# A change to a kernel

A Trainium2 kernel in Tile for eight cores. Each change is traced through the code before it is run; then its result is given, and at the end why.

## The inputs

From the reference program:

~~~python
kernel_name = 'mk_macaron_d1_jaxref_r4_59a0f5'
~~~

The reference program's inputs, by name, type and shape, before any split over the cores:

~~~text
L0_attn_x: bfloat16 [8, 1024, 256]
L0_attn_W: bfloat16 [256, 256]
L0_attn_k_norm_w: bfloat16 [16]
L0_attn_o_norm_w: bfloat16 [256]
L0_attn_o_norm_b: bfloat16 [256]
L0_attn_eta_raw: bfloat16 [16]
L0_attn_lam_logit: bfloat16 [16]
L0_ffn_wf: bfloat16 [256, 256]
L0_ffn_uf: bfloat16 [256, 256]
L0_ffn_bf: bfloat16 [256]
L0_ffn_wi: bfloat16 [256, 256]
L0_ffn_ui: bfloat16 [256, 256]
L0_ffn_bi: bfloat16 [256]
L0_ffn_wc: bfloat16 [256, 256]
L0_ffn_uc: bfloat16 [256, 256]
L0_ffn_bc: bfloat16 [256]
L0_ffn_wo: bfloat16 [256, 256]
L0_ffn_uo: bfloat16 [256, 256]
L0_ffn_bo: bfloat16 [256]
L0_ffn_in_c: bfloat16 [256]
~~~

## The kernel

This version passes the check below.

~~~python
import numpy as np
import ml_dtypes
import concourse.bass as bass
import concourse.tile as tile
from concourse import mybir
from concourse.libnrt import PhysicalAddress, get_dma_mask_from_physical, logical_to_physical_core_id
BF = mybir.dt.bfloat16
F32 = mybir.dt.float32
I32 = mybir.dt.int32
ALU = mybir.AluOpType
ACTF = mybir.ActivationFunctionType
GROUPS = [list(range(8))]
EPS_RMS = float(np.finfo(np.float32).eps)
def input_shard_spec():
    return {"L0_attn_x": (None, ("core_a", "core_b", "hbm"), None)}
def _consts():
    p = np.arange(128)
    bf, f, s, o = {}, {}, {}, {}
    bf["ident"] = np.eye(128)
    bf["neg"] = -np.eye(128)
    bf["m8"] = p[:, None] // 16 == np.arange(8)[None, :]
    bf["i32"] = p[:, None] % 32 == np.arange(32)[None, :]
    bf["s0"] = p[:, None] % 32 - 16 == np.arange(16)[None, :]
    bf["aug"] = (p[:, None] == np.arange(128)[None, :]) & (p[:, None] % 32 >= 16)
    f["m8"] = p[:, None] // 16 == np.arange(8)[None, :]
    f["m4"] = p[:, None] // 32 == np.arange(4)[None, :]
    f["h4"] = (p[:, None] // 16) % 4 == np.arange(4)[None, :]
    h = np.arange(16)
    s["ohbh"] = p[None, :] % 16 == h[:, None]
    s["oh4"] = p[None, :] // 32 == h[:, None] % 4
    s["hq"] = h[:, None] // 4 == np.arange(4)[None, :]
    s["id16"] = np.eye(16)
    s["ones"] = np.ones((16, 128))
    m = np.arange(33)
    j = p % 32
    to = np.zeros((33, 16, 128))
    for i in range(16):
        to[:, i, :] = (32 - m[:, None] == 16 + i - j[None, :]) & (j[None, :] < 16)
    o["to"] = to.reshape(33, 2048)
    o["e1"] = 32 - m[:, None] == j[None, :] + 1
    o["e2"] = 32 - m[:, None] == 31 - j[None, :]
    return bf, f, s, o
def _pack(d, dt):
    offs, arrs, o = {}, [], 0
    for k, v in d.items():
        offs[k] = (o, v.shape[1])
        arrs.append(v.astype(np.float32))
        o += v.shape[1]
    return np.ascontiguousarray(np.concatenate(arrs, 1).astype(dt)), offs
class K:
    pass
def kernel(tc, ins, outs):
    with tc.sbuf_pool(name="pers", bufs=1) as pp:
        _body(tc, tc.nc, pp, ins, outs)
def _body(tc, nc, pp, ins, outs):
    V, S, P, G = nc.vector, nc.scalar, nc.tensor, nc.gpsimd
    mm = nc.tensor.matmul
    packs = [_pack(d, t) for d, t in zip(_consts(), (ml_dtypes.bfloat16, np.float32, np.float32, ml_dtypes.bfloat16))]
    drams = [nc.inline_tensor(a, name=f"cst{i}") for i, (a, _) in enumerate(packs)]
    bg_aug = nc.inline_tensor(np.ascontiguousarray(np.tile(_consts()[0]["aug"], (1, 48)).astype(ml_dtypes.bfloat16)), name="bg_aug")
    bg_zero = nc.inline_tensor(np.zeros((1, 8192), ml_dtypes.bfloat16), name="bg_zero")
    ctile = [pp.tile(list(packs[i][0].shape), (BF, F32, F32)[i], name=f"cst{i}") for i in range(3)]
    def C(i, k):
        o, n = packs[i][1][k]
        return ctile[i][:, o:o + n]
    def copy(eng, out, in_, scale=None):
        if eng is S:
            S.activation(out, in_, ACTF.Copy, **({} if scale is None else {"scale": scale}))
        elif scale is None:
            eng.tensor_copy(out, in_)
        else:
            eng.tensor_scalar(out, in_, scale, None, op0=ALU.mult)
    late = []
    ylast, op_ = [], [None]
    def after(a, b, sync=False):
        tc.add_manual_dep(a.ins, b.ins.name, mybir.DependencyInfo(mybir.DependencyClass.Sync if sync else mybir.DependencyClass.NoSync, mybir.DependencyReason.DATA), reason="order")
    alt = [0]
    def evac(out, in_):
        alt[0] ^= 1
        copy(S if alt[0] else V, out, in_)
    x0 = pp.tile([128, 8, 256], BF, name="x0")
    X1 = pp.tile([128, 8, 256], BF, name="X1")
    x1b = pp.tile([128, 8, 256], BF, name="x1b")
    wT = {k: pp.tile([128, 2, 256], BF, name=f"T_{k}") for k in
          ("wi", "wc", "wf", "ui", "uc", "uf", "wo", "uo", "W")}
    nat = {}
    ident = C(0, "ident")
    tb = K()
    c0 = pp.tile([128, 2], BF, name="c0")
    TU = pp.tile([128, 16, 16], BF, name="TU")
    TO = pp.tile([128, 16, 16], BF, name="TO")
    W1 = pp.tile([128, 16, 16], BF, name="W1")
    W2 = pp.tile([128, 16, 16], BF, name="W2")
    LAM = pp.tile([128, 4, 4, 16], BF, name="LAM")
    onw = pp.tile([128, 256], BF, name="onw")
    onb = pp.tile([128, 256], BF, name="onb")
    rhs16 = pp.tile([128, 16], BF, name="rhs16")
    mw4 = pp.tile([128, 4], F32, name="mw4")
    bbc = pp.tile([128, 16], F32, name="bbc")
    epsr = pp.tile([128, 1], F32, name="epsr")
    nhalf = pp.tile([128, 8], F32, name="nhalf")
    dummy = pp.tile([128, 1], F32, name="dummy")
    OTbs = [pp.tile([128, 8, 16, 64], BF, name=f"OTb{h}") for h in range(2)]
    Ktms = [pp.tile([128, 4, 64, 16], BF, name=f"Ktm{h}") for h in range(2)]
    Mbs = [pp.tile([128, 48, 4, 32], BF, name=f"Mb{h}") for h in range(2)]
    Eb = pp.tile([128, 28, 4, 32], BF, name="Eb")
    Sall = pp.tile([128, 8, 64], BF, name="Sall")
    aug = C(0, "aug").rearrange("p (a y) -> p a y", a=4)[:, :, 16:32]
    xr_ = ins["L0_attn_x"][:, :, :].rearrange("b p d -> p b d")
    IN = {"W": "L0_attn_W"}
    def src(k):
        return ins[IN.get(k, "L0_ffn_" + k)]
    def rstd(pool, mv, eps, name, pw=True):
        n = mv.shape[1]
        if pw:
            r = pool.tile([128, 2, n], F32, name=f"r_{name}")
            G.tensor_scalar(r[:, 0], mv[:, :, 1], eps, None, op0=ALU.add)
            G.tensor_tensor(r[:, 1], r[:, 0], nhalf[:, 0:n], op=ALU.pow)
            return r[:, 1]
        t = pool.tile([128, 6, n], F32, name=f"rt_{name}")
        v, y, a, h, p, r = (t[:, k] for k in range(6))
        V.tensor_scalar(v, mv[:, :, 1], eps, None, op0=ALU.add)
        V.tensor_scalar(y.bitcast(I32), v.bitcast(I32), -0.5, float(0x5F3759DF), op0=ALU.mult, op1=ALU.add)
        for k in range(2):
            dst = h if k == 0 else r
            src_ = y if k == 0 else h
            V.tensor_tensor(a, src_, src_, op=ALU.mult)
            V.tensor_tensor(a, a, v, op=ALU.mult)
            V.tensor_scalar(a, a, -0.5, 1.5, op0=ALU.mult, op1=ALU.add)
            V.tensor_tensor(dst, a, src_, op=ALU.mult)
        return r
    def stats(pool, srcs, name):
        n = len(srcs)
        st = pool.tile([128, n, 6], F32, name=f"st_{name}")
        mv = pool.tile([128, n, 2], F32, name=f"mv_{name}")
        for k, a in enumerate(srcs):
            V.bn_stats(st[:, k, :], a)
            V.bn_aggr(mv[:, k, :], st[:, k, :])
        return mv
    natp = tc.sbuf_pool(name="nat", bufs=1)
    np_ = natp.__enter__()
    oh = np_.tile(list(packs[3][0].shape), BF, name="oh")
    def OH(k):
        o, n = packs[3][1][k]
        return oh[:, o:o + n]
    def loadw(k, eng):
        nat[k] = np_.tile([128, 2, 256], BF, name=f"n_{k}")
        eng.dma_start(out=nat[k][:], in_=src(k)[:, :].rearrange("(mc p) i -> p mc i", p=128))
    warm = np_.tile([128, 512], BF, name="warm")
    V.memset(warm[:], 0.0)
    hd = np_.tile([16, 3], BF, name="hd")
    cin = np_.tile([128, 2], BF, name="cin")
    nc.sync.dma_start(out=x0[:, 0:2, :], in_=xr_[:, 0:2, :])
    S.dma_start(out=ctile[0][:], in_=drams[0][:, :])
    for k in ("wi", "ui", "wc", "uc"):
        loadw(k, nc.sync)
    for k in ("wf", "uf"):
        loadw(k, nc.sync)
    nc.sync.dma_start(out=x0[:, 2:8, :], in_=xr_[:, 2:8, :])
    for k in ("wo", "uo", "W"):
        loadw(k, nc.sync)
    V.memset(nhalf[:], -0.5)
    V.memset(epsr[:], EPS_RMS)
    for w, bnm in (("wi", "bi"), ("wc", "bc"), ("wf", "bf"), ("wo", "bo")):
        G.dma_start(out=wT[w][127:128, 1, :], in_=ins["L0_ffn_" + bnm][:].unsqueeze(0))
    with nc.allow_non_contiguous_dma(reason="tiny"):
        G.dma_start(out=cin[:], in_=ins["L0_ffn_in_c"][:].rearrange("(m p) -> p m", p=128))
        for k, nm in enumerate(("L0_attn_lam_logit", "L0_attn_eta_raw", "L0_attn_k_norm_w")):
            G.dma_start(out=hd[:, k:k + 1], in_=ins[nm][:].unsqueeze(1))
    G.dma_start(out=ctile[2][:], in_=drams[2][:, :])
    G.dma_start(out=oh[:], in_=drams[3][:, :])
    G.dma_start(out=ctile[1][:], in_=drams[1][:, :])
    G.dma_start(out=onw[:], in_=ins["L0_attn_o_norm_w"][:].partition_broadcast(128))
    last_in = G.dma_start(out=onb[:], in_=ins["L0_attn_o_norm_b"][:].partition_broadcast(128))
    def backgrounds():
        for c in range(8):
            G.memset(OTbs[0][:, c:c + 1].rearrange("p a b c -> p (a b c)").bitcast(F32), 0.0)
        for h in range(2):
            for c in range(4):
                G.memset(Ktms[h][:, c].rearrange("p b c -> p (b c)").bitcast(F32), 0.0)
        G.tensor_scalar(onw[:], onw[:], 2.0, None, op0=ALU.mult)
        G.tensor_scalar(onb[:], onb[:], 2.0, None, op0=ALU.mult)
        G.tensor_copy(Sall[:, 0, :].rearrange("p (g e) -> p g e", g=4), C(0, "s0").unsqueeze(1).to_broadcast([128, 4, 16]))
    for h in range(2):
        after(nc.sync.dma_start(out=Mbs[h][:].rearrange("p n a y -> p (n a y)"), in_=bg_aug[:, :]), last_in, True)
    nc.sync.dma_start(out=Eb[:].rearrange("p n a y -> p (n a y)"), in_=bg_aug[:, 0:28 * 128])
    nc.sync.dma_start(out=OTbs[1][:].rearrange("p a b c -> p (a b c)"), in_=bg_zero[:, :].flatten().partition_broadcast(128))
    def transpose_w(psp, k, eng, fold):
        ps = psp.tile([128, 512], F32, name="tp", tag="ps")
        for kc in range(2):
            for mc in range(2):
                o = ps[:, kc * 256 + mc * 128:kc * 256 + mc * 128 + 128]
                first = kc == 0 and mc == 0
                last = kc == 1 and mc == 1
                if fold:
                    mm(o, nat[k][:, mc, 255:256].to_broadcast([128, 128]), C(0, "neg"), start=first, stop=False)
                mm(o, nat[k][:, mc, kc * 128:kc * 128 + 128], ident, start=first and not fold, stop=last)
        if fold:
            copy(eng, wT[k][:, 0, :], ps[:, 0:256])
            copy(eng, wT[k][0:127, 1, :], ps[0:127, 256:512])
        else:
            copy(eng, wT[k][:].rearrange("p a b -> p (a b)"), ps[:])
    tbl = {}
    def tables_a(psp):
        t = np_.tile([16, 8], F32, name="hv")
        lam, oml, b = t[:, 0:1], t[:, 1:2], t[:, 3:4]
        S.activation(lam, hd[:, 0:1], ACTF.Sigmoid)
        S.activation(oml, hd[:, 0:1], ACTF.Sigmoid, scale=-1.0)
        S.activation(t[:, 2:3], hd[:, 1:2], ACTF.Tanh)
        G.tensor_tensor(b, oml, t[:, 2:3], op=ALU.mult)
        G.tensor_scalar(b, b, 1.0 / 16.0, None, op0=ALU.mult)
        G.tensor_tensor(t[:, 4:5], hd[:, 2:3], hd[:, 2:3], op=ALU.mult)
        Pd = np_.tile([16, 33], F32, name="Pd")
        sq = np_.tile([16, 6], F32, name="sq")
        G.memset(Pd[:, 32:33], 1.0)
        G.tensor_copy(Pd[:, 31:32], lam)
        G.tensor_copy(sq[:, 0:1], lam)
        for k in range(1, 6):
            G.tensor_tensor(sq[:, k:k + 1], sq[:, k - 1:k], sq[:, k - 1:k], op=ALU.mult)
            n = 1 << k
            w = min(n, 33 - n)
            G.tensor_scalar(Pd[:, 33 - n - w:33 - n], Pd[:, 33 - w:33], sq[:, k:k + 1], None, op0=ALU.mult)
        rh = np_.tile([16, 96], F32, name="rh")
        G.tensor_copy(rh[:, 0:16], C(2, "id16"))
        G.tensor_scalar(rh[:, 16:32], C(2, "id16"), b, None, op0=ALU.mult)
        G.tensor_scalar(rh[:, 32:48], C(2, "id16"), t[:, 4:5], None, op0=ALU.mult)
        G.tensor_scalar(rh[:, 48:63], Pd[:, 17:32], b, None, op0=ALU.mult)
        G.tensor_scalar(rh[:, 64:68], C(2, "hq"), Pd[:, 0:1], None, op0=ALU.mult)
        G.tensor_copy(rh[:, 63:64], t[:, 4:5])
        Vp = np_.tile([128, 31], BF, name="Vp")
        G.memset(Vp[:], 0.0)
        G.tensor_scalar(rhs16[:, 0:8], C(0, "m8"), 1.0 / 16.0, None, op0=ALU.mult)
        tbl.update(t=t, Pd=Pd, rh=rh, Vp=Vp)
    def tables_b(psp):
        t, Pd, rh, Vp = (tbl[k] for k in ("t", "Pd", "rh", "Vp"))
        ps = psp.tile([128, 512], F32, name="tp", tag="ps")
        mm(ps[0:33, 0:32], Pd[:], rh[:, 0:32], start=True, stop=True)
        mm(ps[:, 32:64], C(2, "ones"), rh[:, 16:48], start=True, stop=True)
        mm(ps[:, 64:80], C(2, "ohbh"), rh[:, 48:64], start=True, stop=True)
        mm(ps[:, 80:84], C(2, "oh4"), rh[:, 64:68], start=True, stop=True)
        PT = np_.tile([33, 32], BF, name="PT")
        hb = np_.tile([128, 52], F32, name="hb")
        V.tensor_copy(PT[:], ps[0:33, 0:32])
        V.tensor_copy(hb[:], ps[:, 32:84])
        w2row, vv, w2col, l32 = hb[:, 16:32], hb[:, 32:47], hb[:, 47:48], hb[:, 48:52]
        G.tensor_copy(bbc[:], hb[:, 0:16])
        ps2 = psp.tile([128, 512], F32, name="tp", tag="ps")
        for i in range(16):
            mm(ps2[:, i * 16:i * 16 + 16], OH("to")[:, i * 128:i * 128 + 128], PT[:, 16:32], start=True, stop=True)
        mm(ps2[:, 256:272], OH("e1"), PT[:, 0:16], start=True, stop=True)
        mm(ps2[:, 272:288], OH("e2"), PT[:, 16:32], start=True, stop=True)
        V.tensor_copy(TO[:], ps2[:, 0:256].rearrange("p (i h) -> p i h", i=16))
        e12 = np_.tile([128, 2, 16], F32, name="e12")
        V.tensor_copy(e12[:], ps2[:, 256:288].rearrange("p (a h) -> p a h", a=2))
        G.tensor_copy(Vp[:, 0:15], vv)
        for i in range(16):
            V.tensor_copy(TU[:, i, :], Vp[:, 15 - i:31 - i])
        G.tensor_copy(W1[:], e12[:, 0, :].unsqueeze(2).to_broadcast([128, 16, 16]))
        G.tensor_tensor(W2[:], e12[:, 1, :].unsqueeze(2).to_broadcast([128, 16, 16]),
                        w2row.unsqueeze(1).to_broadcast([128, 16, 16]), op=ALU.mult)
        for hq in range(4):
            G.tensor_scalar(LAM[:, hq], C(0, "i32")[:, 0:16].unsqueeze(1).to_broadcast([128, 4, 16]), l32[:, hq:hq + 1], None, op0=ALU.mult)
        G.tensor_scalar(rhs16[:, 8:16], C(0, "m8"), w2col, None, op0=ALU.mult)
        G.tensor_scalar(mw4[:], C(1, "h4"), w2col, None, op0=ALU.mult)
    XG = (("wi", "ui", 0), ("wf", "uf", 1), ("wc", "uc", 2))
    def ffn(ph, stages, early, hooks, finish):
        with tc.sbuf_pool(name=f"f{ph}", bufs=1) as sp, tc.sbuf_pool(name=f"g{ph}", bufs=2) as wk, \
                tc.psum_pool(name=f"pg{ph}", bufs=1) as pg, tc.psum_pool(name=f"ph{ph}", bufs=4) as php:
            xn = sp.tile([128, 8, 256], BF, name="xn")
            xT = sp.tile([128, 8, 2, 128], BF, name="xT")
            cfin = sp.tile([128, 2, 128], BF, name="cfin")
            V.memset(xn[:, :, 255:256], 1.0)
            def tr(b):
                ps = php.tile([128, 512], F32, name="tr", tag="ps")
                for kc in range(2):
                    mm(ps[:, kc * 128:kc * 128 + 128], xn[:, b, kc * 128:kc * 128 + 128], ident, start=True, stop=True)
                copy(S, xT[:, b].rearrange("p k q -> p (k q)"), ps[:, 0:256])
            def warmup(n, t, dep=None):
                wps = pg.tile([128, 512], F32, name="warm", tag="pc1")
                for k in range(n):
                    op = mm(wps[:], t[:, 0:128], t, start=True, stop=True)
                    if dep is not None:
                        after(op, dep)
            if ph == 1:
                warmup(6, warm[:])
            st = stages(xn, sp, php)
            next(st)
            if ph == 2:
                warmup(22, wT["W"][:].rearrange("p a b -> p (a b)"), ylast[0])
            if early is not None:
                early(php)
            next(st)
            tr(0)
            gc = []
            for s in range(2):
                g = wk.tile([128, 256], BF, name="gc", tag=f"gc{s}")
                V.tensor_copy(g[:, 128:256].rearrange("p (a b) -> p a b", a=2), c0[:].unsqueeze(2).to_broadcast([128, 2, 64]))
                gc.append(g)
            tr(1)
            next(st)
            hp = []
            def hpart(q):
                ps = php.tile([128, 512], F32, name="h", tag="ps")
                for e in range(2):
                    for kc in range(2):
                        mm(ps[:, e * 256:e * 256 + 256], xT[:, 2 * q + e, kc, :], wT["wo"][:, kc, :],
                           start=(e == 0 and kc == 0), stop=False)
                hp.append(ps)
            for t in range(8):
                for s in range(2):
                    pf = pg.tile([128, 256], F32, name="pf", tag=f"pf{s}")
                    pc = pg.tile([128, 128], F32, name="pc", tag=f"pc{s}")
                    def part(which, r):
                        for w, u, g in (XG[2], XG[0], XG[1]):
                            for mc in range(2):
                                o = pc[:, mc * 64:mc * 64 + 64] if g == 2 else pf[:, g * 128 + mc * 64:g * 128 + mc * 64 + 64]
                                for kc in range(2):
                                    st = which == 0 and g != 1 and mc == 0 and kc == 0
                                    en = which == 1 and g != 0 and mc == 1 and kc == 1
                                    mm(o, wT[(w, u)[which]][:, kc, mc * 128:mc * 128 + 128], r(kc), start=st, stop=en)
                    part(0, lambda kc: xT[:, t, kc, s * 64:s * 64 + 64])
                    part(1, lambda kc: gc[s][:, 128 + kc * 64:192 + kc * 64])
                    sg = wk.tile([128, 256], BF, name="sg", tag=f"sg{s}")
                    S.activation(gc[s][:, 0:128], pc[:], ACTF.Tanh)
                    S.activation(sg[:], pf[:], ACTF.Sigmoid)
                    pr = wk.tile([128, 256], BF, name="pr", tag=f"pr{s}")
                    V.tensor_tensor(pr[:], sg[:], gc[s][:], op=ALU.mult)
                    if t < 7:
                        g = wk.tile([128, 256], BF, name="gc", tag=f"gc{s}")
                        V.tensor_tensor(g[:, 128:256], pr[:, 0:128], pr[:, 128:256], op=ALU.add)
                        gc[s] = g
                    else:
                        V.tensor_tensor(cfin[:, :, s * 64:s * 64 + 64], pr[:, 0:128].rearrange("p (a b) -> p a b", a=2),
                                        pr[:, 128:256].rearrange("p (a b) -> p a b", a=2), op=ALU.add)
                if t + 2 < 8:
                    tr(t + 2)
                if t == 0:
                    for _ in st:
                        pass
                if t in hooks:
                    hooks[t](php)
                if t >= 6:
                    hpart(2 * t - 12)
                    hpart(2 * t - 11)
            for q in range(4):
                for kc in range(2):
                    mm(hp[q][:], cfin[:, kc, :], wT["uo"][:, kc, :].unsqueeze(1).to_broadcast([128, 2, 256]),
                       start=False, stop=(kc == 1))
                hh = wk.tile([128, 512], BF, name="hh", tag="hh")
                S.activation(hh[:], hp[q][:], ACTF.Tanh)
                finish(q, hh)
    def stages1(xn, sp, php):
        def prep(bs):
            n = f"l{bs[0]}"
            mv = stats(sp, [x0[:, b, :] for b in bs], n)
            r = rstd(sp, mv, 1e-5, n, bs[0] > 2)
            for k, b in enumerate(bs):
                V.tensor_scalar(xn[:, b, 0:255], x0[:, b, 0:255], mv[:, k, 0:1], r[:, k:k + 1], op0=ALU.subtract, op1=ALU.mult)
        prep([0, 1])
        yield
        yield
        prep([2, 3])
        yield
        prep([4, 5, 6, 7])
    def early(psp):
        for n, (k, fold) in enumerate((("wi", 1), ("ui", 0), ("wc", 1), ("uc", 0), ("wf", 1), ("uf", 0))):
            transpose_w(psp, k, V if k in ("ui", "uc") else S, fold)
        V.tensor_copy(c0[:], cin[:])
    def hook_x1b(psp):
        V.tensor_scalar(x1b[:], x0[:], 2.0, None, op0=ALU.mult)
    def hook(*fs):
        return lambda p: [f(p) for f in fs]
    hooks1 = {0: hook(tables_a, lambda p: backgrounds()), 1: lambda p: transpose_w(p, "wo", S, 1), 2: lambda p: transpose_w(p, "uo", S, 0),
              3: lambda p: transpose_w(p, "W", S, 0), 4: tables_b, 5: hook_x1b}
    def fin1(q, hh):
        o = slice(2 * q, 2 * q + 2)
        V.tensor_tensor(X1[:, o, :].rearrange("p a b -> p (a b)"), hh[:], x1b[:, o, :].rearrange("p a b -> p (a b)"), op=ALU.add)
    ffn(1, stages1, early, hooks1, fin1)
    S.activation(dummy[:], X1[:, 7, 0:1], ACTF.Sqrt, bias=epsr[:], scale=0.0)
    natp.__exit__(None, None, None)
    tailp = tc.sbuf_pool(name="tail", bufs=1)
    tl = tailp.__enter__()
    HT = tl.tile([128, 32, 128], BF, name="HT")
    pay = tl.tile([128, 8, 64], BF, name="pay")
    Er = tl.tile([128, 8, 64], BF, name="Er")
    Sin = tl.tile([128, 8, 64], BF, name="Sin")
    def masked(out, in_, m, eng=None):
        copy(eng or V, out, in_, m)
    def half(hb, sp, wk, ps_):
        bs = slice(4 * hb, 4 * hb + 4)
        n = f"{hb}"
        def T_(shape, name, tag=None, dt=BF):
            return sp.tile(shape, dt, name=name + n, tag=(tag or name) + n)
        def bank(name):
            return ps_.tile([128, 512], F32, name=name + n, tag="ps")
        OTb, Ktm, Mb = OTbs[hb], Ktms[hb], Mbs[hb]
        mv = stats(sp, [X1[:, 4 * hb + k, :] for k in range(4)], "a" + n)
        r = rstd(sp, mv, 4e-5, "a" + n)
        xn = T_([128, 4, 256], "axn")
        for k in range(4):
            V.tensor_scalar(xn[:, k, :], X1[:, 4 * hb + k, :], mv[:, k, 0:1], r[:, k:k + 1], op0=ALU.subtract, op1=ALU.mult)
        yield
        xT = T_([128, 4, 2, 128], "axT")
        sq = T_([128, 4, 2, 128], "asq", tag="asq")
        xps = []
        for k2 in range(2):
            ps = bank("xt")
            for k in range(2):
                for kc in range(2):
                    mm(ps[:, (k * 2 + kc) * 128:(k * 2 + kc) * 128 + 128], xn[:, 2 * k2 + k, kc * 128:kc * 128 + 128], ident, start=True, stop=True)
            S.activation(sq[:, 2 * k2:2 * k2 + 2].rearrange("p a b c -> p (a b c)"), ps[:], ACTF.Square)
            xps.append(ps)
        pss = bank("ss")
        for k in range(8):
            mm(pss[:, k * 16:k * 16 + 16], sq[:, k // 2, k % 2, :], rhs16[:], start=True, stop=True)
        sv = pss[:, 0:128].rearrange("p (k a h) -> p k a h", k=8, a=2)
        sk = T_([128, 8, 8], "sk", dt=F32)
        rk = T_([128, 64], "rk", dt=F32)
        S.activation(sk[:], sv[:, :, 0, :], ACTF.Sqrt, bias=epsr[:])
        if hb == 1:
            S.activation(dummy[:], sk[:, 0, 0:1], ACTF.Sigmoid)
        V.reciprocal(rk[:], sk[:].rearrange("p a b -> p (a b)"))
        kk = T_([128, 8, 8], "kk", dt=F32)
        S.activation(kk[:], sv[:, :, 1, :], ACTF.Copy)
        for k2 in range(2):
            copy(S, xT[:, 2 * k2:2 * k2 + 2].rearrange("p a b c -> p (a b c)"), xps[k2][:])
        kp = T_([128, 64, 16], "kp")
        kpf = kp[:].rearrange("p (b h) d -> p b (h d)", b=4)
        KT = T_([128, 8, 128], "KT")
        Db = T_([128, 64, 8, 16], "Db")
        KTm = Db[:].rearrange("p a b c -> p (a b c)")[:, 0:4096].rearrange("p (a k q) -> p a k q", a=4, k=8)
        for k2 in range(2):
            pr = slice(32 * k2, 32 * k2 + 32)
            V.tensor_tensor(kp[:, pr], xn[:, 2 * k2:2 * k2 + 2].rearrange("p b (h d) -> p (b h) d", d=16),
                            rk[:, pr].unsqueeze(2).to_broadcast([128, 32, 16]), op=ALU.mult)
            ps = bank("kt")
            for k in range(2):
                for kc in range(2):
                    mm(ps[:, (k * 2 + kc) * 128:(k * 2 + kc) * 128 + 128], kpf[:, 2 * k2 + k, kc * 128:kc * 128 + 128], ident, start=True, stop=True)
            copy(S, KT[:, 4 * k2:4 * k2 + 4].rearrange("p a b -> p (a b)"), ps[:])
        yield
        for a in range(4):
            masked(KTm[:, a], KT[:], mw4[:, a:a + 1], (V, V, S, V)[a])
        NG = T_([128, 32, 64], "NG")
        for g in range(2):
            gp = [bank("gr") for _ in range(2)]
            for a in range(4):
                for c in range(4):
                    for q in range(2):
                        s = slice(64 * q, 64 * q + 64)
                        mm(gp[q][32 * c:32 * c + 32, a * 128:a * 128 + 128], KT[s, 4 * g + a, 32 * c:32 * c + 32],
                           KTm[s, :, 4 * g + a, 32 * c:32 * c + 32], start=True, stop=True)
            for q in range(2):
                out = NG[:].rearrange("k i (g a q e) -> k g q a e i", g=2, a=4, q=2)[:, g, q]
                copy((S, V)[q], out, gp[q][:].rearrange("k (a e i) -> k a e i", a=4, e=4))
        yield
        T = T_([128, 16, 16, 4], "T", tag="KT")
        idv = ident.rearrange("k (a c h j) -> k a h c j", a=2, c=2, h=2)
        for ig in range(2):
            ps = bank("un")
            pv = ps[:].rearrange("p (i u j) -> p i u j", i=8, u=4)
            for k in range(8):
                for hf in range(2):
                    for c2 in range(2):
                        mm(pv[64 * c2:64 * c2 + 64, k, 2 * hf:2 * hf + 2], NG[:, 16 * hf + ig * 8 + k, :], idv[:, c2, hf], start=True, stop=True)
            V.tensor_tensor(T[:, ig * 8:ig * 8 + 8].rearrange("p i j u -> p i u j"), pv,
                            TU[:, ig * 8:ig * 8 + 8].unsqueeze(2).to_broadcast([128, 8, 4, 16]), op=ALU.mult)
        V.memset(T[:].rearrange("p i j u -> p (i j) u")[:, 0:256:17, :], 1.0)
        yield
        OT = T_([128, 16, 64], "OT", tag="asq")
        G.tensor_tensor(OT[:].rearrange("k i (b h) -> k i b h", b=4), NG[:, 16:32].rearrange("k i (b h) -> k i b h", b=4),
                        TO[:].unsqueeze(2).to_broadcast([128, 16, 4, 16]), op=ALU.mult)
        for c in range(4):
            nc.sync.dma_start(out=OTb[32 * c:32 * c + 16, 2 * c + 1], in_=OT[32 * c:32 * c + 16])
        R = T_([128, 64, 32], "R")
        Kt = T_([128, 64, 16], "Kt")
        w1 = W1[:].unsqueeze(1).to_broadcast([128, 4, 16, 16])
        w2 = W2[:].unsqueeze(1).to_broadcast([128, 4, 16, 16])
        kp4 = kp[:].rearrange("p (b h) d -> p b h d", b=4)
        G.tensor_tensor(R[:].rearrange("p (b h) e -> p b h e", b=4)[:, :, :, 0:16], kp4, w1, op=ALU.mult)
        late.append(G.tensor_tensor(Kt[:].rearrange("p (b h) d -> p b h d", b=4), kp4, w2, op=ALU.mult))
        for c in range(4):
            q = slice(32 * c, 32 * c + 32)
            nc.sync.dma_start(out=Ktm[q, c], in_=Kt[q])
        F = T_([128, 64], "F", dt=F32)
        G.tensor_copy(F[:].rearrange("p (a b) -> p a b", a=8), kk[:])
        for f in (rk, rk):
            G.tensor_tensor(F[:], F[:], f[:], op=ALU.mult)
        G.tensor_tensor(F[:].rearrange("p (b h) -> p b h", b=4), F[:].rearrange("p (b h) -> p b h", b=4),
                        bbc[:].unsqueeze(1).to_broadcast([128, 4, 16]), op=ALU.mult)
        G.tensor_scalar(F[:], F[:], 1.0, None, op0=ALU.add)
        for k2 in range(2):
            ps = bank("st")
            for k in range(2):
                for kc in range(2):
                    mm(ps[:, k * 256:k * 256 + 256], xT[:, 2 * k2 + k, kc, :], wT["W"][:, kc, :],
                       start=(k == 0 and kc == 0), stop=(k == 1 and kc == 1))
            copy(S, R[:, 32 * k2:32 * k2 + 32, 16:32], ps[:].rearrange("p (h d) -> p h d", d=16))
        yield
        for k in range(1, 15):
            ni, nj = 15 - k, k
            tmp = wk.tile([128, 256], BF, name="tmp", tag="tmp" + n)
            tv = tmp[:, 0:ni * nj * 4].rearrange("p (i j u) -> p i j u", i=ni, j=nj)
            V.tensor_tensor(tv, T[:, k + 1:16, k, :].unsqueeze(2).to_broadcast([128, ni, nj, 4]),
                            T[:, k, 0:k, :].unsqueeze(1).to_broadcast([128, ni, nj, 4]), op=ALU.mult)
            V.tensor_tensor(T[:, k + 1:16, 0:k, :], T[:, k + 1:16, 0:k, :], tv, op=ALU.add)
            yield
        tq = T_([128, 16, 2, 2, 16], "tq", tag="axn")
        Dd = T_([128, 64, 16], "Dd", tag="axT")
        for c1 in range(2):
            copy((S, V)[c1], tq[:, :, c1], T[:].rearrange("p i j (h c) -> p i c h j", c=2)[:, :, c1])
        for ig in range(2):
            ps = bank("bk")
            for k in range(8):
                for c2 in range(2):
                    s = slice(64 * c2, 64 * c2 + 64)
                    mm(ps[s, k * 64:k * 64 + 64], tq[s, ig * 8 + k].rearrange("p c h j -> p (c h j)"), ident[s, s], start=True, stop=True)
            copy(S, Dd[:, :, ig * 8:ig * 8 + 8].rearrange("p q i -> p i q"), ps[:].rearrange("p (i q) -> p i q", i=8))
        for u in range(8):
            masked(Db[:, :, u, :], Dd[:], C(1, "m8")[:, u:u + 1], (V, V, S, V, V, S, V, V)[u])
        yield
        H = T_([128, 64, 32], "H", tag="NG")
        HF = R
        MT = T_([128, 4, 16, 16], "MT", tag="kp")
        Zs, Vs = {}, {}
        Dl = Db[:].rearrange("k p u i -> k p (u i)")
        Ol = OTb[:].rearrange("k u i p -> k p (u i)")
        def apply(lhs, rhs, k):
            ps = bank("ap")
            for p in range(16):
                mm(ps[:, p * 32:p * 32 + 32], lhs[:, 16 * k + p], rhs(p), start=True, stop=True)
            return ps[:].rearrange("p (a b) -> p a b", b=32)
        def a1(k):
            z = apply(Dl, lambda p: R[:, 16 * k + p, :], k)
            Zs[k] = wk.tile([128, 16, 32], BF, name="Zs", tag="Zs" + n)
            copy(S, Zs[k][:], z)
        def a2(k):
            z = apply(Ol, lambda p: Zs[k][:, p, :], k)
            Vs[k] = wk.tile([128, 16, 32], BF, name="Vs", tag="Vs" + n)
            V.tensor_tensor(Vs[k][:], z, R[:, 16 * k:16 * k + 16, :], op=ALU.add)
        def a3(k):
            z = apply(Dl, lambda p: Vs[k][:, p, :], k)
            copy(S, H[:, 16 * k:16 * k + 16, :], z)
            G.tensor_tensor(HF[:, 16 * k:16 * k + 16, :], H[:, 16 * k:16 * k + 16, :],
                            F[:, 16 * k:16 * k + 16].unsqueeze(2).to_broadcast([128, 16, 32]), op=ALU.mult)
        tr_ps = {}
        def trans(k):
            if k % 2 == 0:
                tr_ps[0] = bank("tn")
                mm(tr_ps[0][:], ident, LAM[:].rearrange("p a b c -> p (a b c)").unsqueeze(1).to_broadcast([128, 2, 256]), start=True, stop=False)
            ps = tr_ps[0]
            for p in range(16):
                r, g = p % 4, (k % 2) * 4 + p // 4
                mm(ps[32 * r:32 * r + 32, g * 64:g * 64 + 64], H[:, 16 * k + p, :], Ktm[:, :, 16 * k + p, :],
                   start=False, stop=(k % 2 == 1 and p >= 12))
            if k % 2 == 1:
                g0 = (k // 2) * 8
                copy(V, MT[:, :, g0:g0 + 8, :], ps[:].rearrange("p (g c y) -> p c g y", g=8, c=4))
        a1(0)
        yield
        a1(1)
        yield
        for k in range(4):
            a2(k)
            yield
            if k + 2 < 4:
                a1(k + 2)
                yield
            a3(k)
            yield
            if k > 0:
                trans(k - 1)
                yield
        trans(3)
        yield
        for a in range(4):
            masked(Mb[:, :, a, 0:16], MT[:, 0:3].rearrange("p c g y -> p (c g) y"), C(1, "m4")[:, a:a + 1], (V, V, S, V)[a])
        Ml = Mb[:].rearrange("p n a y -> p n (a y)")
        Pc = [None]
        Pb = [None]
        PbT = Db[:].rearrange("p a b c -> p (a b c)").rearrange("p (c g a y) -> p c g a y", c=4, g=16, a=4)
        yield
        for c in range(3):
            ps = bank("ch")
            for g in range(16):
                mm(ps[:, g * 32:g * 32 + 32], Ml[:, c * 16 + g], C(0, "i32") if c == 0 else Pc[c][:, g, :], start=True, stop=True)
            pc = T_([128, 16, 64], f"P{c}", tag=("KT", "axn", "axT")[c])[:, :, 0:32]
            copy(S, pc, ps[:].rearrange("p (g y) -> p g y", g=16))
            Pc.append(pc)
            yield
        for a in range(4):
            masked(PbT[:, 2, :, a, :], Pc[3], C(1, "m4")[:, a:a + 1])
        ps = bank("py")
        for g in range(16):
            mm(ps[:, g * 16:g * 16 + 16], PbT[:, 2, g].rearrange("p a y -> p (a y)"), MT[:, 3, g, :], start=True, stop=True)
        copy(S if hb == 0 else V, pay[:, bs, :].rearrange("p b e -> p (b e)"), ps[:, 0:256])
        yield "pay"
        for g4 in range(4):
            ps = bank("ht")
            for k in range(4):
                g = g4 * 4 + k
                mm(ps[:, k * 128:k * 128 + 128], HF[:, 4 * g:4 * g + 4, :].rearrange("p a b -> p (a b)"), ident, start=True, stop=True)
            evac(HT[:, 16 * hb + 4 * g4:16 * hb + 4 * g4 + 4, :].rearrange("p g t -> p (g t)"), ps[:])
            yield
        for c in range(1, 4):
            if c < 3:
                for a in range(4):
                    masked(PbT[:, c - 1, :, a, :], Pc[c], C(1, "m4")[:, a:a + 1], (V, S, V, V)[a])
            ps = bank("hh")
            q = slice(32 * c, 32 * c + 32)
            for g in range(16):
                mm(ps[:, g * 32:g * 32 + 32], PbT[:, c - 1, g].rearrange("p a y -> p (a y)"), HT[:, 16 * hb + g, q], start=True, stop=True)
            evac(HT[:, 16 * hb:16 * hb + 16, q], ps[:].rearrange("p (g t) -> p g t", g=16))
            yield
    with tc.sbuf_pool(name="att", bufs=1) as sp, tc.sbuf_pool(name="atw", bufs=2) as wk, tc.psum_pool(name="aps0", bufs=4) as pa0, tc.psum_pool(name="aps1", bufs=4) as pa1:
        gens = [half(0, sp, wk, pa0), half(1, sp, wk, pa1)]
        for g in gens:
            while next(g) != "pay":
                pass
        cctx = tc.collective(replica_groups=GROUPS, shared_outs=[Er[:], Sin[:]], sems=2)
        cc = cctx.__enter__()
        inc = cc.remote_dma_broadcast_einops(Er[:], pay[:], remote_sem=cc.sems[0], rearrange="R p S f -> S p R f")
        cc.wait_inc(cc.sems[0], inc, acquire=[Er[:]])
        for b in range(8):
            op = G.tensor_tensor(x1b[:, b, :], X1[:, b, :], onb[:], op=ALU.add)
            after(op, late[0])
        for g in gens:
            for _ in g:
                pass
        for a in range(4):
            masked(Eb[:, :, a, 0:16], Er[:, 0:7, :].rearrange("p q (g y) -> p (q g) y", g=4), C(1, "m4")[:, a:a + 1])
        for q in range(7):
            ps = pa0.tile([128, 512], F32, name="pf", tag="ps")
            for g in range(4):
                mm(ps[:, g * 16:g * 16 + 16], Eb[:, q * 4 + g].rearrange("p a y -> p (a y)"), Sall[:, q, g * 16:g * 16 + 16], start=True, stop=True)
            copy(V, Sall[:, q + 1, :], ps[:, 0:64])
        inc = cc.remote_dma_broadcast_einops(Sin[:], Sall[:], remote_sem=cc.sems[1], rearrange="R p S f -> S p R f")
        cc.wait_inc(cc.sems[1], inc, acquire=[Sin[:]])
        cctx.__exit__(None, None, None)
    gatp = tc.sbuf_pool(name="gat", bufs=1)
    gp = gatp.__enter__()
    x2 = gp.tile([128, 8, 256], BF, name="x2")
    Sb = gp.tile([128, 32, 4, 16], BF, name="Sb")
    every = [gp.tile([128, 8, 512], BF, name=f"every{q}") for q in range(4)]
    for a in range(4):
        masked(Sb[:, :, a, :], Sin[:].rearrange("p b (g e) -> p (b g) e", g=4), C(1, "m4")[:, a:a + 1], (V, S)[a % 2])
    ypsum = {}
    def stages2(xn, sp, php):
        G2 = ([0, 1], [2, 3], [4, 5, 6, 7])
        yns = {}
        def pa(bs):
            n, b0 = len(bs), bs[0]
            yb = []
            for k in range(0, n, 2):
                ps = php.tile([128, 512], F32, name="y", tag="ps")
                for e in range(2):
                    for hq in range(4):
                        g = (b0 + k + e) * 4 + hq
                        op = mm(ps[:, e * 256 + hq * 64:e * 256 + hq * 64 + 64], HT[:, g, :], Sb[:, g].rearrange("p a e -> p (a e)"), start=True, stop=True)
                    yb.append(ps[:, e * 256:e * 256 + 256])
            op_[0] = op
            mv = stats(sp, yb, f"y{b0}")
            r = rstd(sp, mv, 1e-5, f"y{b0}")
            nm = sp.tile([128, n], F32, name=f"nm{b0}")
            V.scalar_tensor_tensor(nm[:], mv[:, :, 0], -1.0, r, op0=ALU.mult, op1=ALU.mult)
            yn = yns[b0] = sp.tile([128, n, 256], BF, name=f"yn{b0}")
            for k in range(n):
                S.activation(yn[:, k, :], yb[k], ACTF.Identity, bias=nm[:, k:k + 1], scale=r[:, k:k + 1])
        def pb(bs):
            n, b0 = len(bs), bs[0]
            yn = yns[b0]
            for k in range(0, n, 2):
                bsl = slice(b0 + k, b0 + k + 2)
                V.tensor_tensor(yn[:, k:k + 2], yn[:, k:k + 2], onw[:].unsqueeze(1).to_broadcast([128, 2, 256]), op=ALU.mult)
                V.tensor_tensor(x2[:, bsl, :], yn[:, k:k + 2], x1b[:, bsl, :], op=ALU.add)
            mv = stats(sp, [x2[:, b, :] for b in bs], f"z{b0}")
            r = rstd(sp, mv, 4e-5, f"z{b0}")
            for k, b in enumerate(bs):
                V.tensor_scalar(xn[:, b, 0:255], x2[:, b, 0:255], mv[:, k, 0:1], r[:, k:k + 1], op0=ALU.subtract, op1=ALU.mult)
        for g in G2:
            pa(g)
        ylast.append(op_[0])
        yield
        pb(G2[0])
        yield
        pb(G2[1])
        yield
        pb(G2[2])
    xo = x0
    def fin2(q, hh):
        o = slice(2 * q, 2 * q + 2)
        V.tensor_tensor(hh[:], hh[:], x2[:, o, :].rearrange("p a b -> p (a b)"), op=ALU.add)
        V.tensor_scalar(xo[:, o, :].rearrange("p a b -> p (a b)"), hh[:], 0.5, None, op0=ALU.mult)
    for q in range(4):
        for k in range(4):
            G.memset(every[q][:, 2 * k:2 * k + 2].rearrange("p r f -> p (r f)").bitcast(F32), 0.0)
    ffn(2, stages2, None, {}, fin2)
    xv = xo[:].rearrange("p (q e) d -> p q (e d)", q=4)
    with tc.collective(replica_groups=GROUPS, shared_outs=[e[:] for e in every], sems=4) as cc:
        for arm in tc.SwitchCoreId([mybir.EngineType.Pool], n=512):
            r = arm.logical % 8
            ps = arm.pa.phys
            p0 = logical_to_physical_core_id(arm.logical % 128 - r, arm.node_id_4, trn_type="TRN2")
            to, me = PhysicalAddress.from_phys(p0), PhysicalAddress.from_phys(ps)
            if r == 0:
                cc.wait_entry_barrier(synchronizes=[every[0][:]])
                continue
            reach = get_dma_mask_from_physical(ps % 128, p0 % 128)
            av = [e for e in range(16) if reach >> e & 1]
            mask = sum(1 << av[(4 * r + k) % len(av)] for k in range(4))
            for q in range(4):
                cc.remote_dma(every[q][:, r, :], xv[:, q], remote_sem=cc.sems[q], pid=to.pnc, routing_id=to.rid, dma_engine_mask=mask)
                for own in (0xffff, 0x0fff):
                    cc.remote_sem_update(cc.sems[q], pid=me.pnc, routing_id=me.rid, dma_engine_mask=own)
        for q in range(4):
            cc.wait_inc(cc.sems[q], 28, acquire=[every[q][:]])
    for q in range(4):
        ov = outs[0][2 * q:2 * q + 2, :, :].rearrange("b (r p) d -> p r b d", p=128)
        nc.sync.dma_start(out=ov[:, 0], in_=xv[:, q].rearrange("p (b d) -> p b d", b=2))
        for r in range(1, 8):
            (nc.sync, nc.scalar)[r % 2].dma_start(out=ov[:, r], in_=every[q][:, r, :].rearrange("p (b d) -> p b d", b=2))
    gatp.__exit__(None, None, None)
    tailp.__exit__(None, None, None)
~~~

## The check

Each version is built for the chip and then run in the instruction-level simulator with its race detector on. The run must end, and the outputs must be finite and agree with the reference within bounds. A version can fail by a data race, a semaphore race, a deadlock, NaN or inf, wrong values, a read of memory that it has not written, or a refusal by the build. The simulator fills memory that was never written with NaN and refuses most reads of bytes that still belong to an earlier tile. Tile gives a tile its slot at its first write; tiles of one tag take their slots in the order in which the code first writes them, while other ready work may be reordered; a deadlock over slots is found when the kernel is built.

## Change 1, to the kernel above

~~~diff
--- before.py
+++ after.py
@@ -286,7 +286,7 @@
             st = stages(xn, sp, php)
             next(st)
             if ph == 2:
-                warmup(22, wT["W"][:].rearrange("p a b -> p (a b)"), ylast[0])
+                warmup(22, wT["W"][:].rearrange("p a b -> p (a b)"), ylast[-1])
             if early is not None:
                 early(php)
             next(st)
@@ -334,9 +334,7 @@
                                         pr[:, 128:256].rearrange("p (a b) -> p a b", a=2), op=ALU.add)
                 if t + 2 < 8:
                     tr(t + 2)
-                if t == 0:
-                    for _ in st:
-                        pass
+                next(st, None)
                 if t in hooks:
                     hooks[t](php)
                 if t >= 6:
@@ -646,19 +644,18 @@
         masked(Sb[:, :, a, :], Sin[:].rearrange("p b (g e) -> p (b g) e", g=4), C(1, "m4")[:, a:a + 1], (V, S)[a % 2])
     ypsum = {}
     def stages2(xn, sp, php):
-        G2 = ([0, 1], [2, 3], [4, 5, 6, 7])
-        yns = {}
+        yns, ybs = {}, {}
         def pa(bs):
             n, b0 = len(bs), bs[0]
-            yb = []
-            for k in range(0, n, 2):
-                ps = php.tile([128, 512], F32, name="y", tag="ps")
-                for e in range(2):
-                    for hq in range(4):
-                        g = (b0 + k + e) * 4 + hq
-                        op = mm(ps[:, e * 256 + hq * 64:e * 256 + hq * 64 + 64], HT[:, g, :], Sb[:, g].rearrange("p a e -> p (a e)"), start=True, stop=True)
-                    yb.append(ps[:, e * 256:e * 256 + 256])
-            op_[0] = op
+            for b in bs:
+                if b % 2 == 0:
+                    ybs[b // 2] = php.tile([128, 512], F32, name="y", tag="ps")
+                    for e in range(2):
+                        for hq in range(4):
+                            g = (b + e) * 4 + hq
+                            ylast.append(mm(ybs[b // 2][:, e * 256 + hq * 64:e * 256 + hq * 64 + 64], HT[:, g, :],
+                                            Sb[:, g].rearrange("p a e -> p (a e)"), start=True, stop=True))
+            yb = [ybs[b // 2][:, (b % 2) * 256:(b % 2) * 256 + 256] for b in bs]
             mv = stats(sp, yb, f"y{b0}")
             r = rstd(sp, mv, 1e-5, f"y{b0}")
             nm = sp.tile([128, n], F32, name=f"nm{b0}")
@@ -669,23 +666,25 @@
         def pb(bs):
             n, b0 = len(bs), bs[0]
             yn = yns[b0]
-            for k in range(0, n, 2):
-                bsl = slice(b0 + k, b0 + k + 2)
-                V.tensor_tensor(yn[:, k:k + 2], yn[:, k:k + 2], onw[:].unsqueeze(1).to_broadcast([128, 2, 256]), op=ALU.mult)
-                V.tensor_tensor(x2[:, bsl, :], yn[:, k:k + 2], x1b[:, bsl, :], op=ALU.add)
+            bsl = slice(b0, b0 + n)
+            V.tensor_tensor(yn[:], yn[:], onw[:].unsqueeze(1).to_broadcast([128, n, 256]), op=ALU.mult)
+            V.tensor_tensor(x2[:, bsl, :], yn[:], x1b[:, bsl, :], op=ALU.add)
             mv = stats(sp, [x2[:, b, :] for b in bs], f"z{b0}")
             r = rstd(sp, mv, 4e-5, f"z{b0}")
             for k, b in enumerate(bs):
                 V.tensor_scalar(xn[:, b, 0:255], x2[:, b, 0:255], mv[:, k, 0:1], r[:, k:k + 1], op0=ALU.subtract, op1=ALU.mult)
-        for g in G2:
+        for g in ([0], [1], [2, 3], [4, 5], [6, 7]):
             pa(g)
-        ylast.append(op_[0])
-        yield
-        pb(G2[0])
-        yield
-        pb(G2[1])
-        yield
-        pb(G2[2])
+            if g[0] in (1, 2):
+                pb([g[0] - 1])
+        yield
+        yield
+        yield
+        pb([2, 3])
+        yield
+        pb([4, 5])
+        yield
+        pb([6, 7])
     xo = x0
     def fin2(q, hh):
         o = slice(2 * q, 2 * q + 2)
~~~

### Trace

1. The diff, hunk by hunk.
 - `ffn` warmup: `ylast[0]` becomes `ylast[-1]`, the instruction that 22 warm-up matmuls (PSUM tag `pc1`) are queued behind, phase 2 only.
 - `ffn` t loop: `if t == 0: for _ in st: pass` becomes `next(st, None)` on every trip, in both phases.
 - `stages2` head and `pa`: `G2` goes; a dict `ybs` keeps the PSUM tiles `y` (tag `ps`, 4 slots) by `b // 2`; `ylast.append` is moved to each matmul; `op_[0]` is no longer set.
 - `pb`: the loop over pairs becomes one operation over `n` rows of `yn`, `x2`, `x1b`.
 - Stage order: groups are [0], [1], [2,3], [4,5], [6,7]; `pb([0])` and `pb([1])` move before the first yield; three yields follow in a row, then `pb([2, 3])`, yield, `pb([4, 5])`, yield, `pb([6, 7])`.

2. Warm-up dependency. `ylast` starts as `[]`. In phase 1 `if ph == 2` is false, so nothing indexes it. In phase 2 the first `next(st)` runs every `pa`, which appends 8 matmuls for each of 4 tiles, 32 in all. `ylast[-1]` is then the last matmul of `pa([6, 7])`, b=6, e=1, hq=3, the same instruction that `op_[0]` held before. The edge runs forward on one engine, from an earlier-written matmul to later ones, so it makes no cycle. Closed by `ylast.append(mm(ybs[b // 2]...`.

3. Does the name `st` in the loop still mean the generator? `st = which == 0 and g != 1 and mc == 0 and kc == 0` sits inside `def part(which, r)`, so it is local to `part`. `next(st, None)` in the loop sees the generator made by `st = stages(xn, sp, php)`. Closed.

4. Phase 1 with the new stepping. `stages1` is: `prep([0, 1])`, yield, yield, `prep([2, 3])`, yield, `prep([4, 5, 6, 7])`. The three `next(st)` calls before the loop run `prep([0, 1])`, nothing, and `prep([2, 3])`. At t=0 `tr(2)` reads `xn[:, 2]`, already written; then `next(st, None)` runs `prep([4, 5, 6, 7])` and the generator ends, with the default None. At t=1 to 7 the call returns None. At t=2 `tr(4)` finds row 4 written. Phase 1 traces exactly as before, and it closes.

5. PSUM tiles in `pa`. b=0 creates `ybs[0]`; b=1 is odd and reuses it, at columns 256 to 511 by `(b % 2) * 256`. b=2, 4, 6 create `ybs[1]` to `ybs[3]`. That is four tiles in the four slots of `ph2`. Each tile is 512 fp32, one 2 KiB bank. Could a fifth tile be demanded while one is still to be read? The fifth is in `tr(0)`, written after the first `next(st)`, when all `S.activation(yn[:, k, :], yb[k]...)` reads have been written in the code. No cycle. `warmup` takes `pg` tag `pc1`; `pg` holds pf0, pf1, pc0, pc1, so 4 + 4 = 8 banks as before.

6. Do the matmuls of b=1's half precede its read? With b=0 the loop `for e in range(2)` writes both halves, so `pa([1])` reads columns that are written. Each matmul uses `start=True`; by the Trainium skill's PSUM page `first_mm` clears bits over the bank and not data, so earlier results stay. Closed.

7. Shapes for n=1. `mv` is [128, 1, 2]; `nhalf[:, 0:n]` is [128, 1]; `nm` is [128, 1]; `yn` is [128, 1, 256]. In `pb`, `onw[:].unsqueeze(1).to_broadcast([128, n, 256])` matches `yn[:]`, and `x2[:, bsl, :]` has n rows. Each `pb(bs)` looks up `yns[b0]` with b0 = 0, 1, 2, 4, 6, keys that `pa` set. Tile names `y0, y1, y2, y4, y6` and `z0...` are distinct. `yn` tiles add up to 8 rows of 512 bytes, as before; the small statistics tiles grow in number. Closed.

8. Order of `pb` in the loop over groups. For g=[1], `g[0] in (1, 2)` gives `pb([0])`; for g=[2,3] it gives `pb([1])`. Both follow their `pa`. After the first `next(st)`, rows 0 and 1 of `xn` are written in columns 0 to 254, and column 255 by `V.memset(xn[:, :, 255:256], 1.0)`. `tr(0)` and `tr(1)` are therefore fed.

9. The remaining resumptions in phase 2, counted by hand.
 - next no. 1: the whole group loop, stops at the first yield.
 - next no. 2 (after the warm-up): stops at the second yield, with no work.
 - `tr(0)`, the `gc` start tiles, `tr(1)`.
 - next no. 3: stops at the third yield, with no work.
 - t=0: gates for both s on `xT[:, 0]`, then `if t + 2 < 8: tr(t + 2)`, which is `tr(2)`. Only after it comes `next(st, None)`, no. 4, which runs `pb([2, 3])`.
 The question is who writes `xn[:, 2, 0:255]` before `tr(2)`.

10. Tested against the code. `tr(2)` issues `mm(ps[:, kc * 128:...], xn[:, b, kc * 128:kc * 128 + 128], ident, ...)` with b=2. The writers of `xn` in phase 2 are the memset of column 255 and `V.tensor_scalar(xn[:, b, 0:255], ...)` in `pb`. For b=2 the latter is in `pb([2, 3])`, written after `tr(2)`. Before the diff the third `next(st)` ran `pb(G2[1])`, rows 2 and 3, ahead of t=0; that work now sits one resumption later. Tile takes dependencies from the order of the code, so the read does not wait for the later write. It sees a write-after-read instead and makes `pb([2, 3])` wait for `tr(2)`. The read of row 2 precedes its first write on every schedule.

11. What bytes are there? `xn` is a new tile of pool `f2`, made by `sp.tile([128, 8, 256], BF, name="xn")`. Phase 1's `xn` belonged to pool `f1`, another tile. The bytes of row 2, columns 0 to 254, are either never written or left from tiles of closed pools such as `att`. Either is a read of memory this tile has not written. Which of the two is left open here, since addresses are not given.

12. The later rows. At t=1 `tr(3)` follows `pb([2, 3])` of t=0, and then `pb([4, 5])` runs. At t=2 `tr(4)` is fed, then `pb([6, 7])` runs. At t=3 `tr(5)`, t=4 `tr(6)` and t=5 `tr(7)` are fed. Row 2 alone is early. `x2` for all rows is written by t=2, before `fin2` reads it.

13. Weighing. Every other change closes: dependency target, PSUM slots, shapes, phase 1. One fault remains and is certain: phase 2's `tr(2)` reads `xn` row 2 before any write of it, because three yields consume three `next` calls while t=0 places `tr(2)` ahead of the fourth. It should be met as an unwritten or stale read at that matmul, before a NaN could reach `xT[:, 2]` and the outputs; NaN is the second candidate.

Verdict before the run: it reads memory that it has not written, or goes out of bounds (chance of passing: 3 in 100).

### Result

The version read memory that it had not written, or went out of bounds.

~~~text
concourse.bass_interp.WorkerFailure: Worker process crashed during simulation: 1 (exit code 1), 2 (exit code 1), 3 (exit code 1), 4 (exit code 1), 5 (exit code 1), 6 (exit code 1), 7 (exit code 1), 8 (exit code 1)
Worker 1 raised RuntimeError: Attempt to read data for sbuf tensor xn_2786 (id: 232) accessed memory that's potentially conflicting with
- Dd1_2078 (line 391, id: 212)
- P21_2484 (line 391, id: 225)
~~~

## Trying a fix

Steps 9 to 11 found it: the refused tile xn_2786 (id 232) is phase 2's `xn`, whose unwritten row 2 still belongs to Dd1_2078 (id 212) and P21_2484 (id 225). `pb([2, 3])` must run at the third `next(st)`, before `tr(2)`.

~~~diff
--- before.py
+++ after.py
@@ -680,5 +680,4 @@
         yield
         yield
-        yield
         pb([2, 3])
         yield
~~~

With two yields, the third `next(st)` writes rows 2 and 3 before `tr(2)`. The calls at t=0 and t=1 write rows 4 to 7, ahead of `tr(4)` at t=2. Phase 1 is untouched, and the four `y` tiles still fit their four slots. The remaining risk is a fault that the crash hid in the one-row statistics or the added small tiles; their shapes close in the trace, so it looks small. Chance of passing: 93 in 100.

The patched version passed the check.

The pass, in the simulator and not on a chip, confirms that two yields put `pb([2, 3])` ahead of `tr(2)`. The patch cures the fault; it gives up one trip of the later staging. "must run at the third `next(st)`" is too strong: `next(st, None)` placed before `tr(t + 2)` would also feed row 2. "unwritten row 2" holds for columns 0 to 254; the memset had written column 255.

## Why change 1 failed

The rule comes from the code and the message: for most reads, a tile's bytes must be written, in code order, before they are read. Before the change the third `next(st)` ran `pb(G2[1])` ahead of the t loop, which protected `tr(2)`. A chip would be harmed too (not run): as the code is ordered, batch row 2 would be transposed from stale attention data and would feed the gates and the output.

The trace in hindsight. The forecast before the first run was right. Steps 9 and 10 decided it. Step 11 left open whether the bytes were "never written or left from tiles of closed pools such as `att`"; the message settles that the tile overlaps old tiles of `att`, while the row is inferred from the code. Recounted: 32 matmuls appended, four `y` tiles in four slots, eight banks, phase 1 resumed as before, rows 3 to 7 written before `tr(3)` to `tr(7)`. The patched version passing bears out that no second fault stands in the dependency target, the PSUM reuse or the shapes. Steps 10 and 13 speak too widely of row 2's "first write" and of "any write of it": this holds for columns 0 to 254 only, since the memset had already written column 255.

To carry over. When a generator's stages are split and it is advanced once per loop trip, count every `next` against every `yield` and list, trip by trip, which row is read before that trip's advance; the producer of that row must have run on an earlier advance.
